# A change to a kernel

A Trainium2 kernel in raw Bass. Each change is traced through the code before it is run; then its result is given, and at the end why.

## The inputs

From the reference program:

~~~python
kernel_name = 'mk_conv_seq_d1_conv_nhwc96_r2_b53883'
~~~

The reference program's inputs, by name, type and shape:

~~~text
x: float32 [4, 128, 128, 48]
L0_conv_norm1_g: float32 [48]
L0_conv_norm1_b: float32 [48]
L0_conv_qkv_w: float32 [48, 144]
L0_conv_qkv_b: float32 [144]
L0_conv_proj_w: float32 [48, 48]
L0_conv_proj_b: float32 [48]
L0_conv_rel_bias_table: float32 [225, 3]
L0_conv_norm2_g: float32 [48]
L0_conv_norm2_b: float32 [48]
L0_conv_fc1_w: float32 [48, 192]
L0_conv_fc1_b: float32 [192]
L0_conv_fc2_w: float32 [192, 48]
L0_conv_fc2_b: float32 [48]
~~~

## The kernel

This version passes the check below. Parts that the changes do not touch are left out, as marked.

~~~python
from contextlib import ExitStack
import numpy as np
import concourse.bass as bass
from concourse import mybir
from concourse.alu_op_type import AluOpType as ALU
F32 = mybir.dt.float32
F32R = mybir.dt.float32r
ACT = mybir.ActivationFunctionType
AX = mybir.AxisListType
IMAGES, H, W, C = 4, 128, 128, 48
WIN = 8
TOK = WIN * WIN
HEADS = 3
HD = C // HEADS
HID = 4 * C
SCALE = HD ** -0.5
EPS = 1e-5
STRIPES = IMAGES * H // WIN
BATCHES = STRIPES // 2
QUADS = 8
HALF = 4
C2 = 2 * C
ROW = 2 * WIN * C
REL = 2 * WIN - 1
TABLE = REL * REL
CHUNKS = 2 * HID // 128
MIX = 2 * 2 * HD + 2
V_BUFS = 4
HIGH, LOW = 0, 1
PARTS = ((HIGH, LOW), (LOW, HIGH), (HIGH, HIGH))
GROUPS = 2 * WIN
def swin_block(nc, x, n1g, n1b, qkvw, qkvb, projw, projb, table, n2g, n2b, w1, b1, w2, b2, out):
    with ExitStack() as ctx:
        def sb(name, shape, dtype=F32):
            return ctx.enter_context(nc.sbuf_tensor(name, shape, dtype))
        def ps(name):
            return ctx.enter_context(nc.psum_tensor(name, [128, 512], F32))
        def sem(name):
            return ctx.enter_context(nc.semaphore(name))
# ... lines 40 to 50 left out
        normed = sb("normed", [128, WIN, C2])
# ... lines 52 to 60 left out
        inv_sum = sb("inv_sum", [128, HEADS, 2])
        heads = sb("heads", [128, 2, 2, HEADS, HD])
        heads_t = sb("heads_t", [C2 + 1, WIN, QUADS * 2 * WIN])
        tokens2_t = sb("tokens2_t", [C2 + 1, 2, 2, HALF * 128], F32R)
        hidden = sb("hidden", [128, 2, CHUNKS, HALF * 128])
        wqkv = sb("wqkv", [C2 + 1, 3 * C2])
        wqk_r = sb("wqk_r", [C2 + 1, 2, 2 * C2], F32R)
        wqkv_in = sb("wqkv_in", [C2, 3 * C])
        wproj = sb("wproj", [C2 + 1, C2])
        wfc1 = sb("wfc1", [C2 + 1, 2 * HID])
        wfc1_in = sb("wfc1_in", [C2, HID])
        wproj_in = sb("wproj_in", [C2, C])
        wfc1_r = sb("wfc1_r", [C2 + 1, 2, 2 * HID], F32R)
        wfc2 = sb("wfc2", [128, CHUNKS, C2])
        fc2_bias = sb("fc2_bias", [128, C])
        gains = sb("gains", [C2, 2])
        shifts = sb("shifts", [C2, 2, C2 + 1])
        bias_row = sb("bias_row", [C2 + 1, 3 * C + HID])
        window_mask = sb("window_mask", [C2, 2])
        window_gains = sb("window_gains", [C2, 2, 2])
        pos_in = sb("pos_in", [TOK, HEADS, REL * (WIN - 1) + WIN])
        pos_all = sb("pos_all", [128, HEADS, WIN, WIN])
        pos_high = sb("pos_high", [128, HEADS * TOK], F32R)
        pos = sb("pos", [128, 2, HEADS * TOK], F32R)
        ident = sb("ident", [128, 128])
# ... lines 86 to 89 left out
        turn_ps = ps("turn_ps")
# ... lines 91 to 93 left out
        probs_t_ps = ps("probs_t_ps")
        mixed_ps = ps("mixed_ps")
        heads_t_ps = ps("heads_t_ps")
        fc1_ps = [q_ps, kv_ps, probs_t_ps]
        fc2_ps = scores_ps
        zeroed = sem("zeroed")
        qkv_in = sem("qkv_in")
        table_in = sem("table_in")
        weights_in = sem("weights_in")
        qkv_ok = sem("qkv_ok")
        pos_ok = sem("pos_ok")
        weights_ok = sem("weights_ok")
        rows_ok = sem("rows_ok")
        consts_made = sem("consts_made")
        pool_step = sem("pool_step")
        setup_dve = sem("setup_dve")
        blocks_zeroed = sem("blocks_zeroed")
        bias_mm = sem("bias_mm")
# ... lines 112 to 114 left out
        normed_ok = sem("normed_ok")
        small_step = sem("small_step")
        turned = sem("turned")
# ... lines 118 to 141 left out
        normed2_ok = sem("normed2_ok")
        biased2_ok = sem("biased2_ok")
        small2_step = sem("small2_step")
        turned2 = sem("turned2")
        tokens2_high = sem("tokens2_high")
        tokens2_t_ok = sem("tokens2_t_ok")
        fc1_mm = sem("fc1_mm")
        hidden_ok = sem("hidden_ok")
        fc2_mm = sem("fc2_mm")
        out_ok = sem("out_ok")
        stored = sem("stored")
        QKV_DMAS, TABLE_DMAS, WEIGHT_DMAS = 6, WIN, 15
        SMALL_STEPS = 10
        STATS_CUT = 5
        def wait(eng, semaphore, count):
            if not (isinstance(count, int) and count <= 0):
                eng.wait_ge(semaphore, count)
        def batches(eng, body):
            body(0, True, False)
            with eng.Fori(1, BATCHES - 1) as n:
                body(n, False, False)
            body(BATCHES - 1, False, True)
        def x2_batch(n):
            return x2[:, bass.ds(n * ROW, ROW)].rearrange("p (a j c) -> p a j c", a=2, j=WIN)
        def x2_half(n, half):
            return x2_batch(n)[:, :, HALF * half:HALF * half + HALF, :].rearrange("p a j c -> p j a c")
        def broadcast(ap, axis, count):
            shape = list(ap.shape)
            shape.insert(axis, count)
            return ap.unsqueeze(axis).to_broadcast(shape)
        def token_view(tokens, half):
            view = tokens.rearrange("c k (ai j) -> c j (k ai)", j=WIN)
            return view[:, HALF * half:HALF * half + HALF, :]
        def tokens_low(eng, n, half):
            wait(eng, tokens_high, 2 * n + 1 + half)
            return eng.tensor_tensor(
                token_view(tokens_r[0:C2, LOW, :, :], half), token_view(tokens_t[0:C2, :, :], half),
                token_view(tokens_r[0:C2, HIGH, :, :], half).bitcast(F32), ALU.subtract)
        block = ctx.enter_context(nc.Block())
        @block.sync
        def _(sp):
            def load_front(n):
                for k in range(QUADS):
                    sp.dma_start(x_in[2 * WIN * k:2 * WIN * k + 2 * WIN, :],
                                 x_front[2 * n + k // HALF, k % HALF]).then_inc(x_loaded, 16)
            load_front(0)
            sp.wait_ge(zeroed, 1)
            counts = {qkv_in: 0, table_in: 0, weights_in: 0}
            def load(dst, src, done):
                sp.dma_start(dst, src).then_inc(done, 16)
                counts[done] += 1
            def row(v):
                return v.rearrange("(o n) -> o n", o=1)
            def column(v):
                return v.rearrange("(n o) -> n o", o=1)
            def load_twice(dst, src, done):
                for b in range(2):
                    load(dst[C * b:C * b + C, :], src, done)
            load_twice(wqkv_in[:, :], qkvw, qkv_in)
            load_twice(gains[:, 0:1], column(n1g), qkv_in)
            load(shifts[0:C, 0, C2:C2 + 1], column(n1b), qkv_in)
            load(bias_row[C2:C2 + 1, 0:3 * C], row(qkvb), qkv_in)
            for pi in range(WIN):
                load(pos_in[WIN * pi:WIN * pi + WIN, :, :], bass.AP(
                    table.tensor, REL * pi, [[1, WIN], [TABLE, HEADS], [1, REL * (WIN - 1) + WIN]]), table_in)
            load_twice(wfc1_in[:, :], w1, weights_in)
            load_twice(gains[:, 1:2], column(n2g), weights_in)
            load(shifts[0:C, 1, C2:C2 + 1], column(n2b), weights_in)
            load(bias_row[C2:C2 + 1, 3 * C:3 * C + HID], row(b1), weights_in)
            load_twice(wproj_in[:, :], projw, weights_in)
            for b in range(2):
                load(wproj[C2:C2 + 1, C * b:C * b + C], row(projb), weights_in)
                at = HID * b
                while at < HID * (b + 1):
                    end = min(HID * (b + 1), (at // 128 + 1) * 128)
                    load(wfc2[at % 128:at % 128 + end - at, at // 128, C * b:C * b + C],
                         w2[at - HID * b:end - HID * b, :], weights_in)
                    at = end
            load(fc2_bias[:, :], row(b2).to_broadcast([128, C]), weights_in)
            assert tuple(counts.values()) == (QKV_DMAS, TABLE_DMAS, WEIGHT_DMAS), counts
            def body(n, first, last):
                if not last:
                    wait(sp, small_step, SMALL_STEPS * n + SMALL_STEPS - 1)
                    load_front(n + 1)
                wait(sp, x2_ok, 2 * n)
                for s in range(2):
                    for a in range(2):
                        sp.dma_start(x2[64 * s:64 * s + 64, bass.ds(n * ROW + a * (ROW // 2), ROW // 2)],
                                     x_back[2 * n + s, a]).then_inc(res_loaded, 16)
            batches(sp, body)
            with sp.Fori(0, BATCHES) as n:
                sp.wait_ge(out_ok, 2 * n + 2)
                for s in range(2):
                    for a in range(2):
                        sp.dma_start(out_back[2 * n + s, a],
                                     x2[64 * s:64 * s + 64, bass.ds(n * ROW + a * (ROW // 2), ROW // 2)]
                                     ).then_inc(stored, 16)
            sp.wait_ge(stored, 64 * BATCHES)
        def layer_norm(pool, n, source, step, stats_sem):
            done = SMALL_STEPS * n
            mean_even, mean_odd, sq_even, sq_odd = (stats[:, :, f] for f in (1, 4, 2, 5))
            total, gap, squares, gap2, mean, scaled, quarter, variance = (small[:, f, :] for f in range(8))
            pool.wait_ge(stats_sem, n + 1)
            pool.tensor_tensor(total, mean_even, mean_odd, ALU.add).then_inc(step, 1)
            pool.tensor_tensor(gap, mean_even, mean_odd, ALU.subtract).then_inc(step, 1)
            pool.tensor_tensor(squares, sq_even, sq_odd, ALU.add).then_inc(step, 1)
            pool.wait_ge(step, done + 3)
            pool.tensor_tensor(gap2, gap, gap, ALU.mult).then_inc(step, 1)
            pool.tensor_scalar(mean, total, 0.5, None, ALU.mult).then_inc(step, 1)
            pool.tensor_scalar(scaled, squares, 1.0 / C, EPS, ALU.mult, ALU.add).then_inc(step, 1)
            pool.wait_ge(step, done + 6)
            pool.tensor_tensor(quarter, gap2, fourth[:, :], ALU.mult).then_inc(step, 1)
            pool.wait_ge(step, done + 7)
            pool.tensor_tensor(variance, scaled, quarter, ALU.add).then_inc(step, 1)
            pool.tensor_tensor(centred[:, :, :], source, broadcast(mean, 2, C), ALU.subtract).then_inc(step, 1)
            pool.wait_ge(step, done + 8)
            pool.tensor_tensor(rstd[:, :], variance, minus_half[:, :], ALU.pow).then_inc(step, 1)
            pool.wait_ge(step, done + 10)
        def scale_half(pool, half):
            js = slice(HALF * half, HALF * half + HALF)
            return pool.tensor_tensor(
                normed[:, js, :].rearrange("p j (w c) -> p w j c", w=2),
                centred[:, :, :].rearrange("p (w j) c -> p w j c", w=2)[:, :, js, :],
                broadcast(rstd[:, :].rearrange("p (w j) -> p w j", w=2)[:, :, js], 3, C), ALU.mult)
        @block.gpsimd
        def _(pool):
            pool.memset(wfc2[:, :, :], 0.0)
            pool.memset(shifts[:, :, :], 0.0).then_inc(zeroed, 1)
            pool.memset(ident[:, :], 0.0)
            pool.memset(flip[:, :, :], 0.0)
            pool.memset(minus_half[:, :], -0.5)
            pool.memset(fourth[:, :], 0.25)
            pool.memset(window_mask[:, :], 1.0)
            pool.memset(row_mask[:, :, :], SCALE).then_inc(pool_step, 1)
            pool.wait_ge(pool_step, 1)
            pool.affine_select(out=ident[:, :], in_=ident[:, :], compare_op=ALU.not_equal, fill=1.0,
                               base=0, pattern=[[-1, 128]], channel_multiplier=1)
            pool.affine_select(out=flip[:, :, :], in_=flip[:, :, :], compare_op=ALU.not_equal, fill=1.0,
                               base=1 - TOK, pattern=[[0, 2], [1, TOK]], channel_multiplier=1)
            pool.affine_select(out=window_mask[:, :], in_=window_mask[:, :], compare_op=ALU.is_ge, fill=0.0,
                               base=0, pattern=[[-C, 2]], channel_multiplier=1)
            pool.affine_select(out=row_mask[:, :, :], in_=row_mask[:, :, :], compare_op=ALU.is_ge, fill=0.0,
                               base=0, pattern=[[-2 * HD, HEADS], [-HD, 2]], channel_multiplier=1).then_inc(pool_step, 1)
            pool.wait_ge(pool_step, 2)
            pool.affine_select(out=flip[:, :, :], in_=flip[:, :, :], compare_op=ALU.not_equal, fill=1.0,
                               base=1 - 2 * TOK, pattern=[[0, 2], [1, TOK]], channel_multiplier=1)
            pool.affine_select(out=window_mask[:, :], in_=window_mask[:, :], compare_op=ALU.is_ge, fill=0.0,
                               base=C - 1, pattern=[[C, 2]], channel_multiplier=-1)
            pool.affine_select(out=row_mask[:, :, :], in_=row_mask[:, :, :], compare_op=ALU.is_ge, fill=0.0,
                               base=HD - 1, pattern=[[2 * HD, HEADS], [HD, 2]], channel_multiplier=-1
                               ).then_inc(consts_made, 1)
            def norm_front(n):
                layer_norm(pool, n, x_in[:, :].rearrange("p (g c) -> p g c", c=C), small_step, stats_ok)
                for half in range(2):
                    wait(pool, turned, 2 * n - 1 + half)
                    scale_half(pool, half).then_inc(normed_ok, 1)
            norm_front(0)
            with pool.Fori(1, BATCHES) as n:
                norm_front(n)
                tokens_low(pool, n, 0).then_inc(tokens_low0, 1)
            def norm_back(n):
                layer_norm(pool, n, x2_batch(n).rearrange("p a j c -> p (a j) c"), small2_step, stats2_ok)
                for half in range(2):
                    if isinstance(n, int) and n == 0:
                        pool.wait_ge(turned, 2 * BATCHES - 1 + half)
                    else:
                        pool.wait_ge(turned2, 2 * n - 1 + half)
                    scale_half(pool, half).then_inc(normed2_ok, 1)
            norm_back(0)
            with pool.Fori(1, BATCHES) as n:
                norm_back(n)
        @block.tensor
        def _(pe):
            def turn_tokens(half):
                bank = (turn_ps, q_ps)[half]
                for m in range(HALF):
                    mm = pe.transpose(bank[0:C2, 128 * m:128 * m + 128], normed[:, HALF * half + m, :], ident[:, :])
                mm.then_inc(turned, 1)
            def product(out, left, right):
                for i, (p, q) in enumerate(PARTS):
                    mm = pe.matmul(out, left(p), right(q), start=(i == 0), stop=(i == len(PARTS) - 1))
                return mm
            def project_v(k):
                for m in range(2):
                    pe.matmul(kv_ps[:, 256 + C2 * m:256 + C2 * m + C2], tokens_t[:, k + m, :], wqkv[:, 2 * C2:3 * C2],
                              start=True, stop=True)
            def project_qk(k):
                def tokens(part):
                    return tokens_r[:, part, k:k + 2, :].rearrange("p k t -> p (k t)")
                def weights(m):
                    return lambda part: wqk_r[:, part, C2 * m:C2 * m + C2]
                product(q_ps[0:C2, 0:4 * TOK], weights(0), tokens).then_inc(q_mm, 1)
                product(kv_ps[0:C2, 0:4 * TOK], weights(1), tokens).then_inc(kv_mm, 1)
# ... lines 335 to 344 left out
            def turn_probs(k):
                for h in range(HEADS):
                    mm = pe.transpose(probs_t_ps[:, 128 * h:128 * h + 128],
                                      probs[:, k % 2, h, :, :].rearrange("p a t -> p (a t)"), ident[:, :])
                mm.then_inc(probs_turned, 1)
# ... lines 350 to 357 left out
            def turn_heads(k):
                pe.transpose(heads_t_ps[0:C2, 0:128], heads[:, k % 2, :, :, :].rearrange("p a h d -> p (a h d)"),
                             ident[:, :]).then_inc(heads_turned, 1)
            def project_heads(half):
                bank = (turn_ps, heads_t_ps)[half]
                for m in range(HALF):
                    mm = pe.matmul(bank[:, C2 * m:C2 * m + C2], heads_t[:, HALF * half + m, :], wproj[:, :],
                                   start=True, stop=True)
                mm.then_inc(proj_mm, 1)
            def turn_heads_of(g, k):
                wait(pe, heads_ok, g + 1)
                wait(pe, heads_t_ok, g)
                turn_heads(k)
            def turn_tokens2(half):
                for m in range(HALF):
                    mm = pe.transpose(turn_ps[0:C2, 128 * m:128 * m + 128], normed[:, HALF * half + m, :], ident[:, :])
                mm.then_inc(turned2, 1)
            def fc1_chunk(r, half, chunk):
                wait(pe, hidden_ok, CHUNKS * (r - 1) + chunk + 1)
                product(fc1_ps[chunk][:, :], lambda part: wfc1_r[:, part, 128 * chunk:128 * chunk + 128],
                        lambda part: tokens2_t[:, half, part, :]).then_inc(fc1_mm, 1)
            def fc2(half):
                for m in range(HALF):
                    out_m = fc2_ps[half][:, C2 * m:C2 * m + C2]
                    for chunk in range(CHUNKS):
                        mm = pe.matmul(out_m, hidden[:, half, chunk, 128 * m:128 * m + 128],
                                       wfc2[:, chunk, :], start=(chunk == 0), stop=(chunk == CHUNKS - 1))
                mm.then_inc(fc2_mm, 1)
            def body(n, first, last):
                g0 = QUADS * n
                def turn_older_probs(k):
                    if not (first and k < 2):
                        wait(pe, probs_ok, g0 + k - 1)
                        wait(pe, probs_t_ok, g0 + k - 2)
                        turn_probs(k)
                for k in range(QUADS):
# ... lines 394 to 430 left out
                    if k == 5 and last:
                        wait(pe, normed2_ok, 1)
                        turn_tokens2(0)
                    if k == QUADS - 1 and last:
                        wait(pe, tokens2_t_ok, 1)
                        fc1_chunk(0, 0, 0)
                        fc1_chunk(0, 0, 1)
            pe.wait_ge(zeroed, 1)
            pe.wait_ge(qkv_in, 16 * QKV_DMAS)
            pe.matmul(probs_t_ps[0:C2 + 1, 0:3 * C], shifts[:, 0, :], wqkv_in[:, :], start=True, stop=True
                      ).then_inc(bias_mm, 1)
            pe.wait_ge(consts_made, 1)
            pe.wait_ge(normed_ok, 1)
            turn_tokens(0)
            pe.wait_ge(normed_ok, 2)
            turn_tokens(1)
            pe.wait_ge(qkv_ok, 1)
# ... lines 448 to 450 left out
            pe.wait_ge(tokens_low1, 1)
            project_qk(0)
            pe.wait_ge(weights_in, 16 * WEIGHT_DMAS)
            pe.matmul(mixed_ps[0:C2 + 1, 0:HID], shifts[:, 1, :], wfc1_in[:, :], start=True, stop=True
                      ).then_inc(bias_mm, 1)
            pe.wait_ge(pos_ok, 1)
            batches(pe, body)
# ... lines 458 to 471 left out
            def back(n, first, last):
                for half in range(2):
                    r = 2 * n + half
                    if not (first and half == 0):
                        wait(pe, tokens2_t_ok, r + 1)
                        for chunk in range(CHUNKS):
                            fc1_chunk(r, half, chunk)
                    if not (last and half == 1):
                        wait(pe, normed2_ok, r + 2)
                        turn_tokens2(1 - half)
                    if not (first and half == 0):
                        wait(pe, hidden_ok, CHUNKS * r)
                        fc2(1 - half)
            pe.wait_ge(x2_ok, 2 * BATCHES)
            batches(pe, back)
            pe.wait_ge(hidden_ok, CHUNKS * 2 * BATCHES)
            pe.wait_ge(out_ok, 2 * BATCHES - 2)
            fc2(1)
        @block.scalar
        def _(act):
            def tokens_out(half):
                source = (turn_ps, q_ps)[half][0:C2, :].rearrange("c (j t) -> c j t", j=HALF)
                act.activation(token_view(tokens_t[0:C2, :, :], half), source, ACT.Copy).then_inc(tokens_whole, 1)
                act.activation(token_view(tokens_r[0:C2, HIGH, :, :], half), source, ACT.Copy).then_inc(tokens_high, 1)
            def probs_t_out():
                source = probs_t_ps[:, 0:HEADS * 128].rearrange("p (h q) -> p h q", h=HEADS)
                act.activation(probs_t[:, 0:1, :], source[:, 0:1, :], ACT.Copy).then_inc(first_t_ok, 1)
                act.activation(probs_t[:, 1:HEADS, :], source[:, 1:HEADS, :], ACT.Copy).then_inc(probs_t_ok, 1)
            def k_out(k):
                for h in range(HEADS):
                    rows = slice(2 * HD * h, 2 * HD * h + 2 * HD)
                    at = 2 * TOK * (k % 2)
                    ins = act.activation(k_blocks[rows, k % 2, :, h, :],
                                         kv_ps[rows, at:at + 2 * TOK].rearrange("p (a t) -> p a t", a=2), ACT.Copy)
                ins.then_inc(k_ok, 1)
            def v_out(k):
                for m in range(2):
                    for a in range(2):
# ... lines 510 to 512 left out
                        ins = act.activation(dst[:, :, :, a, :],
                                             kv_ps[rows, at:at + C2].rearrange("p (b h d) -> p b h d", b=2, h=HEADS), ACT.Copy)
                ins.then_inc(v_ok, 1)
            def exp(k):
                act.activation(probs[:, k % 2, :, :, :].rearrange("p h a t -> p a h t"), lowered[:, :, :, :],
                               ACT.Exp).then_inc(probs_ok, 1)
            def tokens2_out(half):
                act.activation(tokens2_t[0:C2, half, HIGH, :], turn_ps[0:C2, :], ACT.Copy).then_inc(tokens2_high, 1)
            def heads_out(k):
                act.activation(heads_t[0:C2, :, 2 * WIN * k:2 * WIN * k + 2 * WIN],
                               heads_t_ps[0:C2, 0:128].rearrange("c (bi j) -> c j bi", j=WIN), ACT.Copy
                               ).then_inc(heads_t_ok, 1)
            def heads_of(g, k):
                wait(act, heads_turned, g + 1)
                heads_out(k % QUADS)
            def body(n, first, last):
                g0 = QUADS * n
                for k in range(QUADS):
# ... lines 531 to 553 left out
                    if k == 5 and not last:
                        wait(act, turned, 2 * n + 3)
                        wait(act, kv_mm, 4 * n + 4)
                        tokens_out(0)
            act.wait_ge(consts_made, 1)
            for target, value in ((heads_t[C2:C2 + 1, :, :].rearrange("p j t -> p (j t)"), 1.0),
                                  (tokens2_t[C2:C2 + 1, 0, HIGH, :], 1.0), (tokens2_t[C2:C2 + 1, 1, HIGH, :], 1.0),
                                  (tokens2_t[C2:C2 + 1, 0, LOW, :], 0.0), (tokens2_t[C2:C2 + 1, 1, LOW, :], 0.0)):
                size = target.shape[1]
                ins = act.activation(target.rearrange("p (r t) -> p r t", t=128),
                                     broadcast(ident[C2:C2 + 1, :], 1, size // 128), ACT.Copy, bias=value, scale=0.0)
            ins.then_inc(rows_ok, 1)
            for half in range(2):
                act.wait_ge(turned, half + 1)
                tokens_out(half)
            act.wait_ge(blocks_zeroed, 1)
            act.wait_ge(kv_mm, 1)
            k_out(0)
            k_out(1)
# ... lines 573 to 580 left out
            def back(n, first, last):
                for half in range(2):
                    r = 2 * n + half
                    for chunk in range(CHUNKS):
                        wait(act, fc1_mm, CHUNKS * r + chunk + 1)
                        act.activation(hidden[:, half, chunk, :], fc1_ps[chunk][:, :], ACT.Gelu
                                       ).then_inc(hidden_ok, 1)
                    if not (last and half == 1):
                        wait(act, turned2, r + 2)
                        tokens2_out(1 - half)
            batches(act, back)
        @block.vector
        def _(dve):
            def take_stats(source, groups):
                for group in groups:
                    ins = dve.bn_stats(stats[:, group, :], source[:, group, :])
                return ins
            x_groups = x_in[:, :].rearrange("p (g c) -> p g c", c=C)
            def stats_back(n, part):
                return take_stats(x2_batch(n).rearrange("p a j c -> p (a j) c"), range(8 * part, 8 * part + 8))
# ... lines 601 to 608 left out
            for a in range(2):
                ins = dve.memset(v_blocks[TOK * a:TOK * a + TOK, :, :, MIX - 2 + a:MIX - 1 + a], 1.0)
            ins.then_inc(blocks_zeroed, 1)
            dve.wait_ge(consts_made, 1)
            dve.tensor_reduce(q_mask[:, :], row_mask[:, :, :].rearrange("p h b -> p b h"), AX.X, ALU.add)
            dve.tensor_copy(flip_r[:, :], flip[:, :, :].rearrange("p b q -> p (b q)"))
            def window_gain(m):
                return dve.tensor_tensor(window_gains[:, m, :], gains[:, m:m + 1].to_broadcast([C2, 2]),
                                         window_mask[:, :], ALU.mult)
            dve.wait_ge(qkv_in, 16 * QKV_DMAS)
            window_gain(0).then_inc(setup_dve, 1)
            dve.wait_ge(setup_dve, 2)
            for b in range(2):
                for m in range(2):
                    at = C2 * m
                    dve.tensor_scalar(
                        wqkv[0:C2, at:at + C2].rearrange("p (h b d) -> p h b d", h=HEADS, b=2)[:, :, b, :],
                        wqkv_in[:, C * m:C * m + C].rearrange("p (h d) -> p h d", h=HEADS),
                        window_gains[:, 0, b:b + 1], None, ALU.mult)
                at = 2 * C2 + C * b
                dve.tensor_scalar(wqkv[0:C2, at:at + C], wqkv_in[:, 2 * C:3 * C], window_gains[:, 0, b:b + 1], None, ALU.mult)
            dve.wait_ge(bias_mm, 1)
            for m in range(2):
                source = slice(C * m, C * m + C)
# ... lines 633 to 655 left out
            for a in range(2):
                dve.tensor_copy(pos[0:TOK, a, :], pos_high[0:TOK, :].bitcast(F32))
                ins = dve.tensor_tensor(pos[TOK:2 * TOK, a, :], pos_flat[TOK:2 * TOK, :],
                                        pos_high[TOK:2 * TOK, :].bitcast(F32), ALU.subtract)
            ins.then_inc(pos_ok, 1)
            def other_weights():
                dve.wait_ge(weights_in, 16 * WEIGHT_DMAS)
                window_gain(1).then_inc(setup_dve, 1)
                dve.wait_ge(setup_dve, 7)
                for b in range(2):
                    dve.tensor_scalar(wfc1[0:C2, HID * b:HID * b + HID], wfc1_in[:, :], window_gains[:, 1, b:b + 1], None, ALU.mult)
                    dve.tensor_scalar(wproj[0:C2, C * b:C * b + C], wproj_in[:, :], window_mask[:, b:b + 1], None, ALU.mult)
                dve.wait_ge(bias_mm, 2)
                dve.tensor_tensor(wfc1[C2:C2 + 1, :].rearrange("p (b n) -> p b n", b=2),
                                  broadcast(mixed_ps[C2:C2 + 1, 0:HID], 1, 2),
                                  broadcast(bias_row[C2:C2 + 1, 3 * C:3 * C + HID], 1, 2), ALU.add).then_inc(setup_dve, 1)
                dve.wait_ge(setup_dve, 8)
                dve.tensor_copy(wfc1_r[:, HIGH, :], wfc1[:, :]).then_inc(setup_dve, 1)
                dve.wait_ge(setup_dve, 9)
                dve.tensor_tensor(wfc1_r[:, LOW, :], wfc1[:, :], wfc1_r[:, HIGH, :].bitcast(F32), ALU.subtract
                                  ).then_inc(weights_ok, 1)
            def q_out():
                dve.tensor_tensor(
                    q_blocks[:, :, :, :, :].rearrange("p k a b q -> p (k a) b q"),
                    broadcast(q_ps[0:C2, 0:4 * TOK].rearrange("p (ka q) -> p ka q", q=TOK), 2, 2),
                    broadcast(broadcast(q_mask[:, :], 1, 4), 3, TOK), ALU.mult).then_inc(q_ok, 1)
            def lower(g, k):
                rows = scores_ps[k % 2][:, 0:2 * HEADS * TOK].rearrange("p (r t) -> p r t", t=TOK)
                dve.tensor_reduce(row_top[:, k % 2, :], rows, AX.X, ALU.max).then_inc(max_ok, 1)
                dve.wait_ge(max_ok, g + 1)
                wait(dve, probs_ok, g)
                dve.tensor_tensor(lowered[:, :, :, :].rearrange("p a h t -> p (a h) t"), rows,
                                  broadcast(row_top[:, k % 2, :], 2, TOK), ALU.subtract).then_inc(lowered_ok, 1)
            def normalise(g, k):
                mixed = mixed_ps[:, 0:HEADS * MIX].rearrange("p (h m) -> p h m", h=HEADS)
                dve.reciprocal(inv_sum[:, :, :], mixed[:, :, MIX - 2:MIX]).then_inc(inv_ok, 1)
                dve.wait_ge(inv_ok, g + 1)
                for b in range(2):
                    rows = slice(TOK * b, TOK * b + TOK)
                    own = mixed[rows, :, 2 * HD * b:2 * HD * b + 2 * HD].rearrange("p h (a d) -> p h a d", a=2)
                    ins = dve.tensor_tensor(heads[rows, k % 2, :, :, :].rearrange("p a h d -> p h a d"), own,
                                            broadcast(inv_sum[rows, :, :], 3, HD), ALU.mult)
                ins.then_inc(heads_ok, 1)
            def tokens2_rest(half):
                dve.tensor_tensor(tokens2_t[0:C2, half, LOW, :], turn_ps[0:C2, :],
                                  tokens2_t[0:C2, half, HIGH, :].bitcast(F32), ALU.subtract).then_inc(tokens2_t_ok, 1)
            def add_proj(n, half):
                tokens = x2_half(n, half)
                bank = (turn_ps, heads_t_ps)[half]
                dve.tensor_tensor(tokens, bank[:, 0:HALF * C2].rearrange("p (j a c) -> p j a c", j=HALF, a=2),
                                  tokens, ALU.add).then_inc(x2_ok, 1)
            def stats_front(n, part):
                if part == 0:
                    wait(dve, small_step, SMALL_STEPS * (n - 1) + 3)
                    wait(dve, x_loaded, 16 * QUADS * (n + 1))
                ins = take_stats(x_groups, (range(STATS_CUT), range(STATS_CUT, GROUPS))[part])
                if part == 1:
                    ins.then_inc(stats_ok, 1)
            def body(n, first, last, more):
                g0 = QUADS * n
                for k in range(QUADS):
# ... lines 717 to 727 left out
                        wait(dve, mixed_mm, g0 + k - 1)
                        normalise(g0 + k - 2, k - 2)
                    if k == 5 and last:
                        wait(dve, tokens2_high, 1)
                        tokens2_rest(0)
                    if k == 6 and not last:
                        tokens_low(dve, n + 1, 1).then_inc(tokens_low1, 1)
                    if last and k in (0, 4):
# ... lines 736 to 770 left out
            def add_mlp(n, half):
                tokens = x2_half(n, half)
                dve.tensor_tensor(tokens, fc2_ps[half][:, 0:HALF * C2].rearrange("p (j a c) -> p j a c", j=HALF, a=2),
                                  tokens, ALU.add).then_inc(out_ok, 1)
            def back(n, first, last, more):
                for half in range(2):
                    r = 2 * n + half
                    if half == 1 and more and not first:
                        wait(dve, small2_step, SMALL_STEPS * (n + 1) + 3)
                        stats_back(n + 2, 0)
                        stats_back(n + 2, 1).then_inc(stats2_ok, 1)
                    if not (last and half == 1):
                        wait(dve, tokens2_high, r + 2)
                        tokens2_rest(1 - half)
                    if half == 0:
                        wait(dve, normed2_ok, 2 * n + 2)
                        residual = x2_batch(n).rearrange("p a j c -> p (a j) c")
                        dve.tensor_tensor(residual, residual, broadcast(fc2_bias[:, :], 1, GROUPS),
                                          ALU.add).then_inc(biased2_ok, 1)
                    if not (first and half == 0):
                        if half == 1:
                            wait(dve, biased2_ok, n + 1)
                        wait(dve, fc2_mm, r)
                        add_mlp(n if half else n - 1, 1 - half)
# ... lines 795 to 801 left out
_P = "L0_conv_"
_INS = ["x"] + [_P + n for n in ("norm1_g", "norm1_b", "qkv_w", "qkv_b", "proj_w", "proj_b", "rel_bias_table",
                                 "norm2_g", "norm2_b", "fc1_w", "fc1_b", "fc2_w", "fc2_b")]
def kernel(**inputs):
# ... lines 806 to 809 left out
    for name in _INS:
# ... lines 811 to 815 left out
        args.append(nc.dram_tensor(f"in_{name}", a.shape, mybir.dt.from_np(a.dtype), kind="ExternalInput").ap())
    args.append(nc.dram_tensor("out", (IMAGES, H, W, C), F32, kind="ExternalOutput").ap())
# ... lines 818 to 821 left out
~~~

## The check

Each version is built for the chip and then run in the instruction-level simulator with its race detector on. The run must end, and the outputs must be finite and agree with the reference within bounds. A version can fail by a data race, a semaphore race, a deadlock, NaN or inf, wrong values, a read of memory that it has not written, or a refusal by the build. The simulator fills memory that was never written with NaN and refuses most reads of bytes that still belong to an earlier tile.

## Change 1, to the kernel above

~~~diff
--- before.py
+++ after.py
@@ -29,6 +29,7 @@
 HIGH, LOW = 0, 1
 PARTS = ((HIGH, LOW), (LOW, HIGH), (HIGH, HIGH))
 GROUPS = 2 * WIN
+PAD = 64
 def swin_block(nc, x, n1g, n1b, qkvw, qkvb, projw, projb, table, n2g, n2b, w1, b1, w2, b2, out):
     with ExitStack() as ctx:
         def sb(name, shape, dtype=F32):
@@ -61,23 +62,29 @@
         inv_sum = sb("inv_sum", [128, HEADS, 2])
         heads = sb("heads", [128, 2, 2, HEADS, HD])
         heads_t = sb("heads_t", [C2 + 1, WIN, QUADS * 2 * WIN])
-        tokens2_t = sb("tokens2_t", [C2 + 1, 2, 2, HALF * 128], F32R)
+        normed2 = sb("normed2", [128, WIN, 2, PAD])
+        tokens2_high = sb("tokens2_high", [128, 2, HALF * 128], F32R)
+        tokens2_both = sb("tokens2_both", [128, 2, 2, HALF * 128], F32R)
         hidden = sb("hidden", [128, 2, CHUNKS, HALF * 128])
         wqkv = sb("wqkv", [C2 + 1, 3 * C2])
         wqk_r = sb("wqk_r", [C2 + 1, 2, 2 * C2], F32R)
         wqkv_in = sb("wqkv_in", [C2, 3 * C])
         wproj = sb("wproj", [C2 + 1, C2])
-        wfc1 = sb("wfc1", [C2 + 1, 2 * HID])
-        wfc1_in = sb("wfc1_in", [C2, HID])
+        wfc1 = sb("wfc1", [128, HID])
+        wfc1_in = sb("wfc1_in", [128, HID])
+        fc1_gain = sb("fc1_gain", [128, 1])
+        fc1_shift = sb("fc1_shift", [C, 128])
         wproj_in = sb("wproj_in", [C2, C])
-        wfc1_r = sb("wfc1_r", [C2 + 1, 2, 2 * HID], F32R)
+        wfc1_high = sb("wfc1_high", [128, HID], F32R)
+        wfc1_shared = sb("wfc1_shared", [128, 2, 128], F32R)
+        wfc1_low = sb("wfc1_low", [128, 2 * HID], F32R)
         wfc2 = sb("wfc2", [128, CHUNKS, C2])
         fc2_bias = sb("fc2_bias", [128, C])
-        gains = sb("gains", [C2, 2])
-        shifts = sb("shifts", [C2, 2, C2 + 1])
-        bias_row = sb("bias_row", [C2 + 1, 3 * C + HID])
+        gains = sb("gains", [C2, 1])
+        shifts = sb("shifts", [C2, C2 + 1])
+        bias_row = sb("bias_row", [C2 + 1, 3 * C])
         window_mask = sb("window_mask", [C2, 2])
-        window_gains = sb("window_gains", [C2, 2, 2])
+        window_gains = sb("window_gains", [C2, 2])
         pos_in = sb("pos_in", [TOK, HEADS, REL * (WIN - 1) + WIN])
         pos_all = sb("pos_all", [128, HEADS, WIN, WIN])
         pos_high = sb("pos_high", [128, HEADS * TOK], F32R)
@@ -143,14 +150,15 @@
         biased2_ok = sem("biased2_ok")
         small2_step = sem("small2_step")
         turned2 = sem("turned2")
-        tokens2_high = sem("tokens2_high")
+        tokens2_high_ok = sem("tokens2_high_ok")
+        tokens2_block_ok = sem("tokens2_block_ok")
         tokens2_t_ok = sem("tokens2_t_ok")
         fc1_mm = sem("fc1_mm")
         hidden_ok = sem("hidden_ok")
         fc2_mm = sem("fc2_mm")
         out_ok = sem("out_ok")
         stored = sem("stored")
-        QKV_DMAS, TABLE_DMAS, WEIGHT_DMAS = 6, WIN, 15
+        QKV_DMAS, TABLE_DMAS, WEIGHT_DMAS = 6, WIN, 17
         SMALL_STEPS = 10
         STATS_CUT = 5
         def wait(eng, semaphore, count):
@@ -199,15 +207,17 @@
                     load(dst[C * b:C * b + C, :], src, done)
             load_twice(wqkv_in[:, :], qkvw, qkv_in)
             load_twice(gains[:, 0:1], column(n1g), qkv_in)
-            load(shifts[0:C, 0, C2:C2 + 1], column(n1b), qkv_in)
+            load(shifts[0:C, C2:C2 + 1], column(n1b), qkv_in)
             load(bias_row[C2:C2 + 1, 0:3 * C], row(qkvb), qkv_in)
             for pi in range(WIN):
                 load(pos_in[WIN * pi:WIN * pi + WIN, :, :], bass.AP(
                     table.tensor, REL * pi, [[1, WIN], [TABLE, HEADS], [1, REL * (WIN - 1) + WIN]]), table_in)
-            load_twice(wfc1_in[:, :], w1, weights_in)
-            load_twice(gains[:, 1:2], column(n2g), weights_in)
-            load(shifts[0:C, 1, C2:C2 + 1], column(n2b), weights_in)
-            load(bias_row[C2:C2 + 1, 3 * C:3 * C + HID], row(b1), weights_in)
+            for a in range(2):
+                at = PAD * a
+                load(wfc1_in[at:at + C, :], w1, weights_in)
+                load(wfc1_in[at + C:at + C + 1, :], row(b1), weights_in)
+                load(fc1_gain[at:at + C, :], column(n2g), weights_in)
+                load(fc1_shift[:, at + C:at + C + 1], column(n2b), weights_in)
             load_twice(wproj_in[:, :], projw, weights_in)
             for b in range(2):
                 load(wproj[C2:C2 + 1, C * b:C * b + C], row(projb), weights_in)
@@ -257,16 +267,19 @@
             pool.wait_ge(step, done + 8)
             pool.tensor_tensor(rstd[:, :], variance, minus_half[:, :], ALU.pow).then_inc(step, 1)
             pool.wait_ge(step, done + 10)
-        def scale_half(pool, half):
+        def scale_half(pool, half, target):
             js = slice(HALF * half, HALF * half + HALF)
             return pool.tensor_tensor(
-                normed[:, js, :].rearrange("p j (w c) -> p w j c", w=2),
+                target[:, :, js, :],
                 centred[:, :, :].rearrange("p (w j) c -> p w j c", w=2)[:, :, js, :],
                 broadcast(rstd[:, :].rearrange("p (w j) -> p w j", w=2)[:, :, js], 3, C), ALU.mult)
         @block.gpsimd
         def _(pool):
             pool.memset(wfc2[:, :, :], 0.0)
-            pool.memset(shifts[:, :, :], 0.0).then_inc(zeroed, 1)
+            pool.memset(wfc1_in[:, :], 0.0)
+            pool.memset(fc1_gain[:, :], 1.0)
+            pool.memset(fc1_shift[:, :], 0.0)
+            pool.memset(shifts[:, :], 0.0).then_inc(zeroed, 1)
             pool.memset(ident[:, :], 0.0)
             pool.memset(flip[:, :, :], 0.0)
             pool.memset(minus_half[:, :], -0.5)
@@ -294,7 +307,7 @@
                 layer_norm(pool, n, x_in[:, :].rearrange("p (g c) -> p g c", c=C), small_step, stats_ok)
                 for half in range(2):
                     wait(pool, turned, 2 * n - 1 + half)
-                    scale_half(pool, half).then_inc(normed_ok, 1)
+                    scale_half(pool, half, normed[:, :, :].rearrange("p j (w c) -> p w j c", w=2)).then_inc(normed_ok, 1)
             norm_front(0)
             with pool.Fori(1, BATCHES) as n:
                 norm_front(n)
@@ -302,11 +315,9 @@
             def norm_back(n):
                 layer_norm(pool, n, x2_batch(n).rearrange("p a j c -> p (a j) c"), small2_step, stats2_ok)
                 for half in range(2):
-                    if isinstance(n, int) and n == 0:
-                        pool.wait_ge(turned, 2 * BATCHES - 1 + half)
-                    else:
-                        pool.wait_ge(turned2, 2 * n - 1 + half)
-                    scale_half(pool, half).then_inc(normed2_ok, 1)
+                    wait(pool, turned2, 2 * n - 1 + half)
+                    target = normed2[:, :, :, 0:C].rearrange("p j w c -> p w j c")
+                    scale_half(pool, half, target).then_inc(normed2_ok, 1)
             norm_back(0)
             with pool.Fori(1, BATCHES) as n:
                 norm_back(n)
@@ -370,12 +381,20 @@
                 turn_heads(k)
             def turn_tokens2(half):
                 for m in range(HALF):
-                    mm = pe.transpose(turn_ps[0:C2, 128 * m:128 * m + 128], normed[:, HALF * half + m, :], ident[:, :])
+                    mm = pe.transpose(turn_ps[:, 128 * m:128 * m + 128],
+                                      normed2[:, HALF * half + m, :, :].rearrange("p w c -> p (w c)"), ident[:, :])
                 mm.then_inc(turned2, 1)
             def fc1_chunk(r, half, chunk):
                 wait(pe, hidden_ok, CHUNKS * (r - 1) + chunk + 1)
-                product(fc1_ps[chunk][:, :], lambda part: wfc1_r[:, part, 128 * chunk:128 * chunk + 128],
-                        lambda part: tokens2_t[:, half, part, :]).then_inc(fc1_mm, 1)
+                bank = fc1_ps[chunk][:, :]
+                pe.matmul(bank, wfc1_low[:, 128 * chunk:128 * chunk + 128], tokens2_high[:, half, :],
+                          start=True, stop=False)
+                terms = {0: ((wfc1_high[:, 0:128], 0),),
+                         1: ((wfc1_shared[:, 0, :], 0), (wfc1_shared[:, 1, :], 1)),
+                         2: ((wfc1_high[:, HID - 128:HID], 1),)}[chunk]
+                for weights, a in terms:
+                    mm = pe.matmul(bank, weights, tokens2_both[:, half, a, :], start=False, stop=(weights is terms[-1][0]))
+                mm.then_inc(fc1_mm, 1)
             def fc2(half):
                 for m in range(HALF):
                     out_m = fc2_ps[half][:, C2 * m:C2 * m + C2]
@@ -433,11 +452,12 @@
                         turn_tokens2(0)
                     if k == QUADS - 1 and last:
                         wait(pe, tokens2_t_ok, 1)
+                        wait(pe, tokens2_block_ok, 1)
                         fc1_chunk(0, 0, 0)
                         fc1_chunk(0, 0, 1)
             pe.wait_ge(zeroed, 1)
             pe.wait_ge(qkv_in, 16 * QKV_DMAS)
-            pe.matmul(probs_t_ps[0:C2 + 1, 0:3 * C], shifts[:, 0, :], wqkv_in[:, :], start=True, stop=True
+            pe.matmul(probs_t_ps[0:C2 + 1, 0:3 * C], shifts[:, :], wqkv_in[:, :], start=True, stop=True
                       ).then_inc(bias_mm, 1)
             pe.wait_ge(consts_made, 1)
             pe.wait_ge(normed_ok, 1)
@@ -451,7 +471,7 @@
             pe.wait_ge(tokens_low1, 1)
             project_qk(0)
             pe.wait_ge(weights_in, 16 * WEIGHT_DMAS)
-            pe.matmul(mixed_ps[0:C2 + 1, 0:HID], shifts[:, 1, :], wfc1_in[:, :], start=True, stop=True
+            pe.matmul(mixed_ps[:, 0:HID], fc1_shift[:, :], wfc1_in[0:C, :], start=True, stop=True
                       ).then_inc(bias_mm, 1)
             pe.wait_ge(pos_ok, 1)
             batches(pe, body)
@@ -474,11 +494,13 @@
                     r = 2 * n + half
                     if not (first and half == 0):
                         wait(pe, tokens2_t_ok, r + 1)
-                        for chunk in range(CHUNKS):
-                            fc1_chunk(r, half, chunk)
+                        wait(pe, tokens2_block_ok, r + 1)
                     if not (last and half == 1):
                         wait(pe, normed2_ok, r + 2)
                         turn_tokens2(1 - half)
+                    if not (first and half == 0):
+                        for chunk in range(CHUNKS):
+                            fc1_chunk(r, half, chunk)
                     if not (first and half == 0):
                         wait(pe, hidden_ok, CHUNKS * r)
                         fc2(1 - half)
@@ -517,7 +539,10 @@
                 act.activation(probs[:, k % 2, :, :, :].rearrange("p h a t -> p a h t"), lowered[:, :, :, :],
                                ACT.Exp).then_inc(probs_ok, 1)
             def tokens2_out(half):
-                act.activation(tokens2_t[0:C2, half, HIGH, :], turn_ps[0:C2, :], ACT.Copy).then_inc(tokens2_high, 1)
+                for a in range(2):
+                    rows = slice(PAD * a, PAD * a + PAD)
+                    act.activation(tokens2_both[rows, half, a, :], turn_ps[rows, :], ACT.Copy).then_inc(tokens2_high_ok, 1)
+                act.activation(tokens2_high[:, half, :], turn_ps[:, :], ACT.Copy).then_inc(tokens2_block_ok, 1)
             def heads_out(k):
                 act.activation(heads_t[0:C2, :, 2 * WIN * k:2 * WIN * k + 2 * WIN],
                                heads_t_ps[0:C2, 0:128].rearrange("c (bi j) -> c j bi", j=WIN), ACT.Copy
@@ -556,13 +581,8 @@
                         wait(act, kv_mm, 4 * n + 4)
                         tokens_out(0)
             act.wait_ge(consts_made, 1)
-            for target, value in ((heads_t[C2:C2 + 1, :, :].rearrange("p j t -> p (j t)"), 1.0),
-                                  (tokens2_t[C2:C2 + 1, 0, HIGH, :], 1.0), (tokens2_t[C2:C2 + 1, 1, HIGH, :], 1.0),
-                                  (tokens2_t[C2:C2 + 1, 0, LOW, :], 0.0), (tokens2_t[C2:C2 + 1, 1, LOW, :], 0.0)):
-                size = target.shape[1]
-                ins = act.activation(target.rearrange("p (r t) -> p r t", t=128),
-                                     broadcast(ident[C2:C2 + 1, :], 1, size // 128), ACT.Copy, bias=value, scale=0.0)
-            ins.then_inc(rows_ok, 1)
+            act.activation(heads_t[C2:C2 + 1, :, :], broadcast(ident[C2:C2 + 1, :], 1, WIN), ACT.Copy, bias=1.0,
+                           scale=0.0).then_inc(rows_ok, 1)
             for half in range(2):
                 act.wait_ge(turned, half + 1)
                 tokens_out(half)
@@ -581,13 +601,13 @@
             def back(n, first, last):
                 for half in range(2):
                     r = 2 * n + half
+                    if not (last and half == 1):
+                        wait(act, turned2, r + 2)
+                        tokens2_out(1 - half)
                     for chunk in range(CHUNKS):
                         wait(act, fc1_mm, CHUNKS * r + chunk + 1)
                         act.activation(hidden[:, half, chunk, :], fc1_ps[chunk][:, :], ACT.Gelu
                                        ).then_inc(hidden_ok, 1)
-                    if not (last and half == 1):
-                        wait(act, turned2, r + 2)
-                        tokens2_out(1 - half)
             batches(act, back)
         @block.vector
         def _(dve):
@@ -612,11 +632,9 @@
             dve.wait_ge(consts_made, 1)
             dve.tensor_reduce(q_mask[:, :], row_mask[:, :, :].rearrange("p h b -> p b h"), AX.X, ALU.add)
             dve.tensor_copy(flip_r[:, :], flip[:, :, :].rearrange("p b q -> p (b q)"))
-            def window_gain(m):
-                return dve.tensor_tensor(window_gains[:, m, :], gains[:, m:m + 1].to_broadcast([C2, 2]),
-                                         window_mask[:, :], ALU.mult)
             dve.wait_ge(qkv_in, 16 * QKV_DMAS)
-            window_gain(0).then_inc(setup_dve, 1)
+            dve.tensor_tensor(window_gains[:, :], gains[:, :].to_broadcast([C2, 2]), window_mask[:, :], ALU.mult
+                              ).then_inc(setup_dve, 1)
             dve.wait_ge(setup_dve, 2)
             for b in range(2):
                 for m in range(2):
@@ -624,9 +642,9 @@
                     dve.tensor_scalar(
                         wqkv[0:C2, at:at + C2].rearrange("p (h b d) -> p h b d", h=HEADS, b=2)[:, :, b, :],
                         wqkv_in[:, C * m:C * m + C].rearrange("p (h d) -> p h d", h=HEADS),
-                        window_gains[:, 0, b:b + 1], None, ALU.mult)
+                        window_gains[:, b:b + 1], None, ALU.mult)
                 at = 2 * C2 + C * b
-                dve.tensor_scalar(wqkv[0:C2, at:at + C], wqkv_in[:, 2 * C:3 * C], window_gains[:, 0, b:b + 1], None, ALU.mult)
+                dve.tensor_scalar(wqkv[0:C2, at:at + C], wqkv_in[:, 2 * C:3 * C], window_gains[:, b:b + 1], None, ALU.mult)
             dve.wait_ge(bias_mm, 1)
             for m in range(2):
                 source = slice(C * m, C * m + C)
@@ -660,20 +678,26 @@
             ins.then_inc(pos_ok, 1)
             def other_weights():
                 dve.wait_ge(weights_in, 16 * WEIGHT_DMAS)
-                window_gain(1).then_inc(setup_dve, 1)
+                for b in range(2):
+                    dve.tensor_scalar(wproj[0:C2, C * b:C * b + C], wproj_in[:, :], window_mask[:, b:b + 1], None, ALU.mult)
+                dve.tensor_scalar(wfc1[:, :], wfc1_in[:, :], fc1_gain[:, 0:1], None, ALU.mult).then_inc(setup_dve, 1)
+                dve.memset(wfc1_shared[:, :, :].bitcast(F32), 0.0)
+                dve.memset(wfc1_low[:, :].bitcast(F32), 0.0)
+                dve.memset(normed2[:, :, :, C:C + 1], 1.0)
+                dve.memset(normed2[:, :, :, C + 1:PAD], 0.0)
+                dve.wait_ge(bias_mm, 2)
                 dve.wait_ge(setup_dve, 7)
-                for b in range(2):
-                    dve.tensor_scalar(wfc1[0:C2, HID * b:HID * b + HID], wfc1_in[:, :], window_gains[:, 1, b:b + 1], None, ALU.mult)
-                    dve.tensor_scalar(wproj[0:C2, C * b:C * b + C], wproj_in[:, :], window_mask[:, b:b + 1], None, ALU.mult)
-                dve.wait_ge(bias_mm, 2)
-                dve.tensor_tensor(wfc1[C2:C2 + 1, :].rearrange("p (b n) -> p b n", b=2),
-                                  broadcast(mixed_ps[C2:C2 + 1, 0:HID], 1, 2),
-                                  broadcast(bias_row[C2:C2 + 1, 3 * C:3 * C + HID], 1, 2), ALU.add).then_inc(setup_dve, 1)
+                dve.tensor_tensor(wfc1[:, :], mixed_ps[:, 0:HID], wfc1[:, :], ALU.add).then_inc(setup_dve, 1)
                 dve.wait_ge(setup_dve, 8)
-                dve.tensor_copy(wfc1_r[:, HIGH, :], wfc1[:, :]).then_inc(setup_dve, 1)
+                dve.tensor_copy(wfc1_high[:, :], wfc1[:, :]).then_inc(setup_dve, 1)
                 dve.wait_ge(setup_dve, 9)
-                dve.tensor_tensor(wfc1_r[:, LOW, :], wfc1[:, :], wfc1_r[:, HIGH, :].bitcast(F32), ALU.subtract
-                                  ).then_inc(weights_ok, 1)
+                for a in range(2):
+                    rows = slice(PAD * a, PAD * a + PAD)
+                    dve.tensor_tensor(wfc1_low[rows, HID * a:HID * a + HID], wfc1[rows, :],
+                                      wfc1_high[rows, :].bitcast(F32), ALU.subtract)
+                    source = slice(0, 64) if a else slice(128, HID)
+                    ins = dve.tensor_copy(wfc1_shared[:, a, 64 * a:64 * a + 64], wfc1_high[:, source].bitcast(F32))
+                ins.then_inc(weights_ok, 1)
             def q_out():
                 dve.tensor_tensor(
                     q_blocks[:, :, :, :, :].rearrange("p k a b q -> p (k a) b q"),
@@ -696,9 +720,13 @@
                     ins = dve.tensor_tensor(heads[rows, k % 2, :, :, :].rearrange("p a h d -> p h a d"), own,
                                             broadcast(inv_sum[rows, :, :], 3, HD), ALU.mult)
                 ins.then_inc(heads_ok, 1)
-            def tokens2_rest(half):
-                dve.tensor_tensor(tokens2_t[0:C2, half, LOW, :], turn_ps[0:C2, :],
-                                  tokens2_t[0:C2, half, HIGH, :].bitcast(F32), ALU.subtract).then_inc(tokens2_t_ok, 1)
+            def tokens2_rest(r, half):
+                for a in range(2):
+                    own, other = slice(PAD * a, PAD * a + PAD), slice(PAD * (1 - a), PAD * (2 - a))
+                    wait(dve, tokens2_high_ok, 2 * r + a + 1)
+                    ins = dve.tensor_tensor(tokens2_both[other, half, a, :], turn_ps[own, :],
+                                            tokens2_both[own, half, a, :].bitcast(F32), ALU.subtract)
+                ins.then_inc(tokens2_t_ok, 1)
             def add_proj(n, half):
                 tokens = x2_half(n, half)
                 bank = (turn_ps, heads_t_ps)[half]
@@ -728,8 +756,7 @@
                         wait(dve, mixed_mm, g0 + k - 1)
                         normalise(g0 + k - 2, k - 2)
                     if k == 5 and last:
-                        wait(dve, tokens2_high, 1)
-                        tokens2_rest(0)
+                        tokens2_rest(0, 0)
                     if k == 6 and not last:
                         tokens_low(dve, n + 1, 1).then_inc(tokens_low1, 1)
                     if last and k in (0, 4):
@@ -775,14 +802,13 @@
             def back(n, first, last, more):
                 for half in range(2):
                     r = 2 * n + half
-                    if half == 1 and more and not first:
+                    if not (last and half == 1):
+                        tokens2_rest(r + 1, 1 - half)
+                    if half == 0 and more and not first:
                         wait(dve, small2_step, SMALL_STEPS * (n + 1) + 3)
                         stats_back(n + 2, 0)
                         stats_back(n + 2, 1).then_inc(stats2_ok, 1)
-                    if not (last and half == 1):
-                        wait(dve, tokens2_high, r + 2)
-                        tokens2_rest(1 - half)
-                    if half == 0:
+                    if half == 1:
                         wait(dve, normed2_ok, 2 * n + 2)
                         residual = x2_batch(n).rearrange("p a j c -> p (a j) c")
                         dve.tensor_tensor(residual, residual, broadcast(fc2_bias[:, :], 1, GROUPS),
~~~

### Trace

1. The hunks, in order.
- `PAD = 64` is added.
- `tokens2_t` becomes `normed2`, `tokens2_high` (now a buffer) and `tokens2_both`.
- `wfc1`, `wfc1_in`, `gains`, `shifts`, `bias_row` and `window_gains` change shape. `fc1_gain`, `fc1_shift`, `wfc1_high`, `wfc1_shared` and `wfc1_low` are new.
- Semaphore `tokens2_high` becomes `tokens2_high_ok` plus `tokens2_block_ok`. `WEIGHT_DMAS` is 17.
- The loads of w1, b1, n2g and n2b are rewritten. `scale_half` gets a target, and three memsets are added before `zeroed`.
- `norm_back` drops its wait on `turned`.
- `turn_tokens2` turns 128 columns. `fc1_chunk` has two or three matmuls of K=128 instead of three of K=97.
- PE `back` turns before fc1; ACT `back` copies tokens before Gelu.
- `tokens2_out`, `tokens2_rest` and `other_weights` are rewritten. DVE `back` is reordered.

2. DMA count. Each `a` gives 4 loads, so 8. `wproj_in` gives 2. Each `b` gives one proj bias and two wfc2 pieces (0–128, 128–192, then 192–256, 256–384), so 6. `fc2_bias` gives 1. The sum is 17, which the assert accepts.

3. Are the zeros in place before the loads? The `wfc1_in`, `fc1_gain` and `fc1_shift` memsets precede `pool.memset(shifts[:, :], 0.0).then_inc(zeroed, 1)`. Each Q7 core works through instructions in turn, and completion needs all eight cores, so `sp.wait_ge(zeroed, 1)` covers them.

4. The folded weight. `fc1_shift` is [48, 128] with n2b in columns 48 and 112, so the matmul into `mixed_ps[:, 0:HID]` gives n2b·w1 on rows 48 and 112 and zero elsewhere. `wfc1_in` holds w1 in rows 0–47 and 64–111, b1 in rows 48 and 112, and zeros in the rest. The gain is n2g on the w1 rows and 1 on the others. The sum is the right weight and bias, twice.

5. `setup_dve` counts. The old code reached 7 with `window_gain(1)`, 8 with the bias add and 9 with the high copy. The new code reaches 7 with the scaled `wfc1`, 8 with the add and 9 with `wfc1_high`, each followed by its wait. `wfc1_low` and `wfc1_shared` are zeroed before the add; their partial writes come after `wait_ge(setup_dve, 9)`.

6. fc1 algebra. HID is 192, so chunk 0 is window 0 columns 0–127; chunk 1 is window 0 columns 128–191 and window 1 columns 0–63; chunk 2 is window 1 columns 64–191.
`wfc1_shared[:, 0, 0:64]` takes columns 128–191 and `[:, 1, 64:128]` takes 0–63, with zeros beside them. `tokens2_both[:, half, a, :]` holds window a's high part on its own 64 rows and its low part on the other 64. As `wfc1_high` repeats on both row halves, the product is Whigh·(high+low). `wfc1_low` is block diagonal and meets `tokens2_high`. The three old terms are all present.
`start=True` is on the first matmul only. `weights is terms[-1][0]` compares the same object, so stop falls on the last one.

7. Bytes never written? `normed2` columns 48–63 are set by two DVE memsets (1.0, then 0.0), columns 0–47 by Pool. DVE issues the memsets in `other_weights`; Pool's `normed2_ok` depends on later DVE statistics, and PE waits on `normed2_ok`. `other_weights` must precede the first use of `wproj`, although its call is in a part left out. The reading stays within written bytes on that basis.
`tokens2_both` is filled by ACT (own rows) and DVE (other rows). PE waits for `tokens2_t_ok` (DVE) and `tokens2_block_ok` (the last ACT copy, so the earlier ACT copies too).

8. Is the removed `turned` wait needed? It protected `normed`, which the front transposes read. `norm_back` now writes `normed2`. For n=0 the counts are -1 and 0, so `wait` emits nothing. For n=1 they are 1 and 2, exactly the transposes of batch 0's halves. Closed.

9. Slot r of `back`, for a cycle. PE waits `tokens2_t_ok` and `tokens2_block_ok` for r+1, then `normed2_ok` for r+2, turns, runs fc1 for r, waits `hidden_ok` 3r, and runs fc2 for r-1. ACT waits `turned2` r+2, copies, then does Gelu r. DVE runs `tokens2_rest(r+1)`.
At r=0 PE skips the fc1 part and turns half 1; ACT copies it, then takes the fc1 results started in the last `body`. At r=1 PE needs `tokens2_t_ok` 2 and `tokens2_block_ok` 2, both from slot 0. At n=5, half 0, DVE has `turned2` ≥ 12 behind it, so Pool's wait for `turned2` 10 is met and `small2_step` 63 arrives. At r=63 neither ACT nor DVE asks for another turn. No cycle appears.

10. Reuse of buffers.
- `tokens2_both` for r+1 overwrites r-1; ACT waits for the turn of slot r, which PE issues after fc1 of r-1. MATMULs complete in program order, as the Trainium skill's TensorE page states.
- `hidden` for r is written after fc1 r, which follows fc2 of r-2.
- The fc2 bank of slot r was last read by `add_mlp` in DVE slot r-2. PE's `tokens2_t_ok` r+1 comes from DVE slot r-1, later in DVE's queue.
- The residual add moves to half 1, before `add_mlp(n, 0)`, with `normed2_ok` 2n+2 and `biased2_ok` n+1 still in force.

11. `tokens2_high_ok` counts. ACT adds 2 per token half, so index r ends at 2r+2. DVE waits 2r+1 and 2r+2. One engine increments, in order. The values meet for r=0, 1 and 63.

12. Can two engines be in `turn_ps` at once? ACT copies rows 0–63, then 64–127, then all 128 rows into `tokens2_high`. DVE's a=0 reads rows 0–63 possibly beside ACT's second copy: different quadrants. DVE's a=1 reads rows 64–127 after count 2r+2, while ACT's third copy reads `turn_ps[:, :]`. No semaphore orders those two reads, and they share a bank and quadrants. ACT's third copy may overlap DVE's a=0 read too. The Trainium skill's PSUM page says read against read by ScalarE and VectorE also raises a collision on the chip. No bytes change between the two reads, so as a data race there is no conflicting access; it fails only if the check counts bank collisions between readers. This stays open.
The next write to the bank is safe: PE waits for both `tokens2_t_ok` and `tokens2_block_ok`.

13. Operand legality. `tokens2_rest` reads PSUM and SBUF from the same partition start and writes 64 partitions away, at 0 or 64; one PSUM input. The memsets of `wfc1_low` and `wfc1_shared` go through `.bitcast(F32)` on F32R buffers; zero is exact in any rounding. The Trainium skill does not say whether a build refuses this, so some risk remains.

14. Space. The tokens and `normed2` add 8192 bytes; `wfc1` loses 768, the split weights add 256, `fc1_shift` adds 512, and `shifts` and `bias_row` lose about 1150. Growth is about 7 KiB; the total cannot be formed.

15. Weighing. Arithmetic, counts, reuse and progress all hold. The riskiest new access is the ACT block copy of `turn_ps` beside DVE's subtract: both are reads, and the following write is held by `wait(pe, tokens2_block_ok, r + 1)`. A bank conflict reported for it would be the first fault; second would be a refusal of the F32R memsets. The forecast is a pass, with that bank overlap as the main doubt.

Verdict before the run: it passes the check (chance of passing: 64 in 100).

### Result

The version failed with a data race.

~~~text
PsumBankConflict: PSUM bank conflict (core 0): DVE READ(turn_ps) and the earlier Activation READ(turn_ps) both use PSUM bank 0, partitions 0-31, and nothing orders them: the earlier instruction is Activation instruction #2414 and engine DVE is only synchronized with Activation instructions through #2412.
Prior Instruction I-1705 : ACT Activation out=[dt.float32r@tokens2_high_set:[[1024, 128], [1, 512]]] in=[dt.float32@turn_ps_set:[[512, 128], [1, 512]], 0, 1, 0] func=ActivationFunctionType.Copy  update:S[tokens2_block_ok]++1
Current Instruction I-2409 : DVE TensorTensor wait:S[tokens2_high_ok]>=1 out=[dt.float32r@tokens2_both_set+131072:[[2048, 64], [1, 512]]] in=[dt.float32@turn_ps_set:[[512, 64], [1, 512]], dt.float32@tokens2_both_set:[[2048, 64], [1, 512]]] op=AluOpType.subtract 
~~~

## Trying a fix

Step 12 left this open. DVE's I-2409 waits only for `tokens2_high_ok` 1, which reaches Activation #2412; the block copy I-1705 is #2414. Rows 0–31 of `turn_ps` overlap; `a=1` has the same gap. Both subtracts must wait for `tokens2_block_ok`, the last copy.

~~~diff
--- before.py
+++ after.py
@@ -724,5 +724,5 @@
                 for a in range(2):
                     own, other = slice(PAD * a, PAD * a + PAD), slice(PAD * (1 - a), PAD * (2 - a))
-                    wait(dve, tokens2_high_ok, 2 * r + a + 1)
+                    wait(dve, tokens2_block_ok, r + 1)
                     ins = dve.tensor_tensor(tokens2_both[other, half, a, :], turn_ps[own, :],
                                             tokens2_both[own, half, a, :].bitcast(F32), ALU.subtract)
~~~

Each `tokens2_out` adds one to `tokens2_block_ok` after its two row copies, so r+1 puts both DVE subtracts behind all three reads of `turn_ps`. ACT's block copy waits for nothing from those subtracts, so no cycle appears, and PE already waits for the same count. `tokens2_high_ok` is left with increments but no waiter, which is harmless. The remaining doubt is a second fault later in the reordered `back`, or one resting on left-out lines. Chance of passing: 80 in 100.

The patched version passed the check.

The pass confirms the bank order: both subtracts now follow all three ACT reads. It does not prove the left-out lines, and the patched version was not run on a chip. The patch cures the fault. It gives up one legal overlap, the `a=0` subtract beside ACT's second copy, which uses other quadrants. `tokens2_high_ok` now has no printed waiter and could go. The order of the copies in `tokens2_out` is another place to mend.

## Why change 1 failed

The Trainium skill's PSUM page gives the rule: two engines may not use one bank × quadrant at once, reads included. Before the change, one ACT copy per half read `turn_ps`, and its increment of `tokens2_high` was the count that DVE waited for.

A chip would be harmed if the reads overlap: that page measured ScalarE-read with VectorE-read raising `PSUM_COLLISION`, with mostly wrong data in the readers. This kernel on a chip: not run.

The trace in hindsight. Step 12 found both overlaps, a=0 and a=1, and cited the rule that covers them. It then set them aside: "No bytes change between the two reads, so as a data race there is no conflicting access". The check reports a bank conflict between two unordered readers as a data race. Step 15 named the overlap as the main doubt and still forecast a pass.

Step 13's doubt, the `.bitcast(F32)` memsets, is settled: they are also in the patched version, so the build takes them.

Step 11's counts were right, but in the patched version `tokens2_rest` no longer waits on them.

Step 14's growth holds: `tokens2_t` held 8192 bytes a partition and `normed2`, `tokens2_high` and `tokens2_both` hold 16384, so 8192 is right there, and with the other terms the growth is about 7 KiB.

To carry over. Any two engines' accesses to the same PSUM bank and quadrant must be ordered, one way or the other, even when both are reads. When an engine's copy out of a bank is split over several instructions, check each of them that shares a quadrant with another engine's access: one of the two must wait for the other.
